# A change to a kernel

A Trainium2 kernel in raw Bass. Each change is traced through the code before it is run; then its result is given, and at the end why.

## The kernel

This version passes the check below.

~~~python
from contextlib import ExitStack
import concourse.bass as bass
from concourse import mybir
P = 128
Q = 32
F32 = mybir.dt.float32
I32 = mybir.dt.int32
ACT = mybir.ActivationFunctionType
ALU = mybir.AluOpType
def dlrm_tower(nc, dense, ids, tables, w_top1, b_top1, w_top2, b_top2, w_top3, out):
    B, D = dense.shape
    F = len(tables)
    NF = F + 1
    H1, H2 = w_top1.shape[1], w_top2.shape[1]
    U = 4
    BLOCKS = B // (U * P)
    BS = U * P
    NG = 4
    NCOL = 28
    CH = NCOL // 4
    TG = 4
    TGROUPS = -(-NF // TG)
    UG = 8
    UNITS = P // (NG * UG)
    N1, N2 = H1 // P, H2 // P
    assert D == P and F < NCOL <= Q and B == BLOCKS * BS
    with ExitStack() as ctx:
        def sb(name, shape, dt=F32):
            return ctx.enter_context(nc.sbuf_tensor(name, shape, dt))
        def psum(name, shape):
            return ctx.enter_context(nc.psum_tensor(name, shape, F32))
        def sem(name):
            return ctx.enter_context(nc.semaphore(name))
        ident = sb("ident", [P, P])
        ids_sb = sb("ids_sb", [P, U, F], I32)
        rows = sb("rows", [P, U, NF, D])
        xt = sb("xt", [P, 2, P, Q])
        dense_t = sb("dense_t", [P, BS])
        feat = sb("feat", [P, CH, BS])
        w1_pairs = sb("w1_pairs", [P, CH, H1])
        w1_dense = sb("w1_dense", [P, 2, H1])
        w1_x = sb("w1_x", [P, H1])
        w2 = sb("w2", [P, N1, H2])
        w3 = sb("w3", [P, N2])
        b1 = sb("b1", [P, N1])
        b2 = sb("b2", [P, N2])
        h1 = sb("h1", [P, N1, BS])
        h2 = sb("h2", [P, N2, BS])
        y = sb("y", [1, B])
        ps_t = [psum(f"ps_t{i}", [P, TG * P]) for i in range(2)]
        ps_g = [psum(f"ps_g{i}", [P, UG, P]) for i in range(2)]
        ps_m = [psum(f"ps_m{i}", [P, BS]) for i in range(2)]
        ident_zero, ident_ready = sem("ident_zero"), sem("ident_ready")
        pads_ready = sem("pads_ready")
        w1_zero, w1_loaded, w1_summed = sem("w1_zero"), sem("w1_loaded"), sem("w1_summed")
        wx_loaded, wr_loaded = sem("wx_loaded"), sem("wr_loaded")
        ids_loaded = [sem(f"ids_loaded{u}") for u in range(U)]
        dense_loaded = [sem(f"dense_loaded{u}") for u in range(U)]
        gathered = [sem(f"gathered{u}") for u in range(U)]
        tiles_begun = sem("tiles_begun")
        slot_free = sem("slot_free")
        t_ready = [sem(f"t_ready{i}") for i in range(2)]
        t_free = [sem(f"t_free{i}") for i in range(2)]
        g_ready = sem("g_ready")
        g_free = [sem(f"g_free{i}") for i in range(2)]
        m_ready = [sem(f"m_ready{i}") for i in range(2)]
        m_free = [sem(f"m_free{i}") for i in range(2)]
        y_stored = sem("y_stored")
        block = ctx.enter_context(nc.Block())
        def pair_row(a, b):
            return D + F + a * (F - 1) - a * (a - 1) // 2 + b - a - 1
        @block.gpsimd
        def _(pool):
            pool.wait_ge(ident_zero, 1)
            nc.gpsimd.affine_select(out=ident[:, :], in_=ident[:, :], compare_op=ALU.not_equal, fill=1.0,
                                    base=0, pattern=[[-1, P]], channel_multiplier=1).then_inc(ident_ready, 1)
            with pool.Fori(0, BLOCKS) as s:
                for u in range(U):
                    pool.wait_ge(ids_loaded[u], 16 * (s + 1))
                    pool.wait_ge(slot_free, U * s + u + 1)
                    pool.sem_inc(tiles_begun, 1)
                    for f in range(F):
                        pool.indirect_dma_start(
                            rows[:, u, f, :], None, tables[f],
                            bass.IndirectOffsetOnAxis(ids_sb[:, u, f:f + 1], 0)).then_inc(gathered[u], 16)
        @block.sync
        def _(sp):
            with sp.Fori(0, BLOCKS) as s:
                for u in range(U):
                    sp.wait_ge(slot_free, U * s + u + 1)
                    sp.dma_start(ids_sb[:, u, :], ids[bass.ds(s * BS + u * P, P), :]).then_inc(ids_loaded[u], 16)
                    sp.dma_start(rows[:, u, F, :], dense[bass.ds(s * BS + u * P, P), :])\
                        .then_inc(dense_loaded[u], 16)
            sp.wait_ge(y_stored, 16 * BLOCKS)
        def move_transposed(eng, copy, parity, s, u):
            for k in range(TGROUPS):
                m = TGROUPS * u + k
                if m % 2 != parity:
                    continue
                n = min(TG, NF - TG * k)
                eng.wait_ge(t_ready[parity], TGROUPS * U // 2 * s + m // 2 + 1)
                src = ps_t[parity][:, 0:n * P].rearrange("p (f b) -> p b f", f=n)
                if k == TGROUPS - 1:
                    copy(dense_t[:, u * P:(u + 1) * P], ps_t[parity][:, (n - 1) * P:n * P])
                copy(xt[:, u % 2, :, TG * k:TG * k + n], src).then_inc(t_free[parity], 1)
        def move_gram(eng, copy, mine, quads, s, u):
            for v in range(UNITS):
                eng.wait_ge(g_ready, UNITS * (U * s + u) + v + 1)
                for q in quads:
                    for j in range(4):
                        src = ps_g[v % 2][Q * q:Q * q + Q, :, q * NCOL:(q + 1) * NCOL]\
                            .rearrange("p i (c j) -> p j i c", j=4)[:, j]
                        b = u * P + v * NG * UG + q
                        dst = feat[Q * j:Q * j + Q, :, b:b + NG * (UG - 1) + 1:NG].rearrange("p c i -> p i c")
                        last = copy(dst, src)
                last.then_inc(g_free[mine], 1)
        @block.vector
        def _(dve):
            nc.vector.memset(ident[:, :], 0.0).then_inc(ident_zero, 1)
            dve.sem_inc(slot_free, U)
            dve.sem_inc(t_free[0], 1)
            dve.sem_inc(g_free[0], 2)
            dve.sem_inc(m_free[1], 1)
            nc.vector.memset(xt[:, :, :, NF:Q], 0.0).then_inc(pads_ready, 1)
            nc.vector.memset(w1_pairs[:, :, :], 0.0).then_inc(w1_zero, 1)
            dve.wait_ge(wx_loaded, 32)
            nc.vector.tensor_tensor(w1_x[:, :], w1_dense[:, 0, :], w1_dense[:, 1, :], ALU.add)\
                .then_inc(w1_summed, 1)
            dve.wait_ge(wr_loaded, 16 * (N1 + N2 + N2 + 1))
            with dve.Fori(0, BLOCKS) as s:
                for u in range(U):
                    move_transposed(dve, nc.vector.tensor_copy, 0, s, u)
                    move_gram(dve, nc.vector.tensor_copy, 0, (0, 1), s, u)
                for k, (dst, bias) in enumerate([(h1[:, 1], b1[:, 1:2]), (h1[:, 3], b1[:, 3:4]),
                                                 (h2[:, 1], b2[:, 1:2])]):
                    dve.wait_ge(m_ready[1], 3 * s + k + 1)
                    nc.vector.tensor_scalar(dst, ps_m[1][:, :], bias, 0.0, ALU.add, ALU.max)\
                        .then_inc(m_free[1], 1)
        @block.scalar
        def _(act):
            act.sem_inc(t_free[1], 1)
            act.sem_inc(g_free[1], 2)
            act.sem_inc(m_free[0], 1)
            act.dma_start(w1_dense[:, 0, :], w_top1[0:D, :]).then_inc(wx_loaded, 16)
            act.dma_start(w1_dense[:, 1, :], w_top1[w_top1.shape[0] - D:, :]).then_inc(wx_loaded, 16)
            act.wait_ge(w1_zero, 1)
            for a in range(F - 1):
                c, j = a // 4, a % 4
                act.dma_start(w1_pairs[Q * j + a + 1:Q * j + F, c, :],
                              w_top1[pair_row(a, a + 1):pair_row(a, F - 1) + 1, :]).then_inc(w1_loaded, 16)
            for j in range(4):
                n = len(range(j, F, 4))
                act.dma_start(w1_pairs[Q * j + F:Q * j + F + 1, 0:n, :],
                              w_top1[D + j:D + F:4, :].unsqueeze(0)).then_inc(w1_loaded, 16)
            act.dma_start(w2[:, :, :], w_top2.rearrange("(k p) n -> p k n", p=P)).then_inc(wr_loaded, 16)
            for k in range(N2):
                act.dma_start(w3[:, k:k + 1], w_top3[k * P:(k + 1) * P, :]).then_inc(wr_loaded, 16)
            for k in range(N1):
                act.dma_start(b1[:, k:k + 1], b_top1[k * P:(k + 1) * P].unsqueeze(1)).then_inc(wr_loaded, 16)
            for k in range(N2):
                act.dma_start(b2[:, k:k + 1], b_top2[k * P:(k + 1) * P].unsqueeze(1)).then_inc(wr_loaded, 16)
            act.wait_ge(wr_loaded, 16 * (N1 + N2 + N2 + 1))
            with act.Fori(0, BLOCKS) as s:
                for u in range(U):
                    move_transposed(act, nc.scalar.copy, 1, s, u)
                    move_gram(act, nc.scalar.copy, 1, (2, 3), s, u)
                for k, (dst, bias) in enumerate([(h1[:, 0], b1[:, 0:1]), (h1[:, 2], b1[:, 2:3]),
                                                 (h2[:, 0], b2[:, 0:1])]):
                    act.wait_ge(m_ready[0], 4 * s + k + 1)
                    nc.scalar.activation(dst, ps_m[0][:, :], ACT.Relu, bias=bias).then_inc(m_free[0], 1)
                act.wait_ge(m_ready[0], 4 * s + 4)
                nc.scalar.copy(y[:, bass.ds(s * BS, BS)], ps_m[0][0:1, :]).then_inc(m_free[0], 1)
                act.wait_ge(m_free[0], 4 * s + 5)
                act.dma_start(out[bass.ds(s * BS, BS), :].rearrange("b o -> o b"),
                              y[:, bass.ds(s * BS, BS)]).then_inc(y_stored, 16)
        @block.tensor
        def _(pe):
            pe.wait_ge(ident_ready, 1)
            pe.wait_ge(pads_ready, 1)
            with pe.Fori(0, BLOCKS) as s:
                for u in range(U):
                    pe.wait_ge(dense_loaded[u], 16 * (s + 1))
                    pe.wait_ge(gathered[u], 16 * F * (s + 1))
                    for k in range(TGROUPS):
                        m = TGROUPS * u + k
                        pe.wait_ge(t_free[m % 2], TGROUPS * U // 2 * s + m // 2 + 1)
                        for i in range(min(TG, NF - TG * k)):
                            last = nc.tensor.transpose(ps_t[m % 2][:, i * P:(i + 1) * P],
                                                       rows[:, u, TG * k + i, :], ident[:, :])
                        last.then_inc(t_ready[m % 2], 1)
                    for i in range(2):
                        pe.wait_ge(t_free[i], TGROUPS * U // 2 * s + (TGROUPS * (u + 1) + 1 - i) // 2 + 1)
                    for v in range(UNITS):
                        for i in range(2):
                            pe.wait_ge(g_free[i], UNITS * U * s + UNITS * u + v + 1)
                        for i in range(UG):
                            b = (v * UG + i) * NG
                            last = nc.tensor.matmul(
                                ps_g[v % 2][:, i, 0:NG * NCOL],
                                xt[:, u % 2, b:b + NG, :],
                                xt[:, u % 2, b:b + NG, 0:NCOL], start=True, stop=True)
                            if v == 0 and i == 0:
                                last.then_inc(slot_free, 1)
                        last.then_inc(g_ready, 1)
                pe.wait_ge(w1_summed, 1)
                pe.wait_ge(w1_loaded, 16 * (F - 1 + 4))
                pe.wait_ge(wr_loaded, 16 * (N1 + N2 + N2 + 1))
                for i in range(2):
                    pe.wait_ge(g_free[i], UNITS * U * (s + 1) + 2)
                for n in range(N1):
                    per = 4 if n % 2 == 0 else 3
                    pe.wait_ge(m_free[n % 2], per * s + n // 2 + 1)
                    nc.tensor.matmul(ps_m[n % 2][:, :], w1_x[:, n * P:(n + 1) * P], dense_t[:, :],
                                     start=True, stop=False)
                    for c in range(CH):
                        last = nc.tensor.matmul(ps_m[n % 2][:, :], w1_pairs[:, c, n * P:(n + 1) * P],
                                                feat[:, c, :], start=False, stop=(c == CH - 1))
                    last.then_inc(m_ready[n % 2], 1)
                for i in range(2):
                    pe.wait_ge(m_free[i], (4 - i) * s + 3)
                for n in range(N2):
                    for k in range(N1):
                        last = nc.tensor.matmul(ps_m[n][:, :], w2[:, k, n * P:(n + 1) * P], h1[:, k, :],
                                                start=(k == 0), stop=(k == N1 - 1))
                    last.then_inc(m_ready[n], 1)
                for i in range(2):
                    pe.wait_ge(m_free[i], (4 - i) * s + 4)
                for k in range(N2):
                    last = nc.tensor.matmul(ps_m[0][0:1, :], w3[:, k:k + 1], h2[:, k, :],
                                            start=(k == 0), stop=(k == N2 - 1))
                last.then_inc(m_ready[0], 1)
_TABLES = 26
_INS = (["r_dense_features", "ids"] + [f"tbl_{f}" for f in range(_TABLES)]
        + ["W_top1", "b_top1", "W_top2", "b_top2", "W_top3"])
def kernel(**inputs):
    import numpy as np
    import concourse.bacc as bacc
    from concourse.bass_utils import run_bass_kernel_spmd
    nc = bacc.Bacc("TRN2", target_bir_lowering=False, num_devices=1)
    arrays, ap = {}, {}
    for name in _INS:
        a = np.ascontiguousarray(inputs[name])
        arrays[f"in_{name}"] = a
        ap[name] = nc.dram_tensor(f"in_{name}", a.shape, mybir.dt.from_np(a.dtype), kind="ExternalInput").ap()
    out = nc.dram_tensor("out_y", (inputs["ids"].shape[0], 1), F32, kind="ExternalOutput").ap()
    dlrm_tower(nc, ap["r_dense_features"], ap["ids"], [ap[f"tbl_{f}"] for f in range(_TABLES)],
               ap["W_top1"], ap["b_top1"], ap["W_top2"], ap["b_top2"], ap["W_top3"], out)
    r = run_bass_kernel_spmd(nc, [arrays], core_ids=[0])
    return r.results[0]["out_y"]
~~~

## The check

Each version is built for the chip and then run in the instruction-level simulator with its race detector on. The run must end, and the outputs must be finite and agree with the reference within bounds. A version can fail by a data race, a semaphore race, a deadlock, NaN or inf, wrong values, a read of memory that it has not written, or a refusal by the build. The simulator fills memory that was never written with NaN and refuses most reads of bytes that still belong to an earlier tile. The race detector takes semaphore waits and drains, with what follows from them, as order. Queue order serves between TensorE's matmuls and transposes, except in the row-tile case below; on another engine it does not order a compute instruction's write after an earlier compute instruction's read, whatever the distance. It also counts as data races, when nothing orders them, two engines on one PSUM bank and 32-partition quadrant, reads included; two matmuls from different row tiles of one tiling mode into one bank and quadrant; and two Pool instructions in which different Q7 cores both read or both write the same 16 partitions, the cores being counted from each operand's start partition. A wait on an engine's compute instruction covers its earlier compute instructions. Most reads of SBUF or PSUM bytes last written under another tensor's name are refused, padding included.

## Change 1, to the kernel above

~~~diff
--- before.py
+++ after.py
@@ -4,26 +4,47 @@
 P = 128
 Q = 32
 F32 = mybir.dt.float32
+F32R = mybir.dt.float32r
 I32 = mybir.dt.int32
 ACT = mybir.ActivationFunctionType
 ALU = mybir.AluOpType
-def dlrm_tower(nc, dense, ids, tables, w_top1, b_top1, w_top2, b_top2, w_top3, out):
+PICKED = (2, 3, 17, 18, 19, 21)
+def runs(fields):
+    out = []
+    for at, f in enumerate(fields):
+        if out and out[-1][1] + out[-1][2] == f:
+            out[-1][2] += 1
+        else:
+            out.append([at, f, 1])
+    return out
+def dlrm_tower(nc, dense, ids, ids_t, tables, w_top1, b_top1, w_top2, b_top2, w_top3, out):
     B, D = dense.shape
     F = len(tables)
     NF = F + 1
     H1, H2 = w_top1.shape[1], w_top2.shape[1]
     U = 4
-    BLOCKS = B // (U * P)
     BS = U * P
+    BLOCKS = B // BS
     NG = 4
     NCOL = 28
     CH = NCOL // 4
-    TG = 4
-    TGROUPS = -(-NF // TG)
     UG = 8
     UNITS = P // (NG * UG)
     N1, N2 = H1 // P, H2 // P
-    assert D == P and F < NCOL <= Q and B == BLOCKS * BS
+    turned = [f for f in range(NF) if f not in PICKED]
+    TG = 4
+    TGROUPS = -(-len(turned) // TG)
+    NT = TGROUPS * U // 2
+    NP = len(PICKED)
+    V = tables[PICKED[0]].shape[0]
+    VC = 8
+    VP = V // VC
+    RING = 4
+    lots = [list(range(-(-NP * u // U), -(-NP * (u + 1) // U))) for u in range(U)]
+    OH = [len(range(i, NP, 2)) for i in range(2)]
+    PER = [OH[0] + 4, OH[1] + 3]
+    assert all(tables[f].shape[0] == V for f in PICKED) and V == VC * VP and VP <= P and VC % RING == 0
+    assert D == P and F < NCOL <= Q and B == BLOCKS * BS and TGROUPS * U % 2 == 0 and BLOCKS > 1
     with ExitStack() as ctx:
         def sb(name, shape, dt=F32):
             return ctx.enter_context(nc.sbuf_tensor(name, shape, dt))
@@ -32,9 +53,17 @@
         def sem(name):
             return ctx.enter_context(nc.semaphore(name))
         ident = sb("ident", [P, P])
-        ids_sb = sb("ids_sb", [P, U, F], I32)
-        rows = sb("rows", [P, U, NF, D])
-        xt = sb("xt", [P, 2, P, Q])
+        ids_sb = sb("ids_sb", [P, B // P, F], I32)
+        ids_now = sb("ids_now", [P, U, F], I32)
+        rows = sb("rows", [P, U, len(turned), D])
+        xt = sb("xt", [P, P, Q])
+        looked = sb("looked", [P, 2, NP, BS])
+        raw = sb("raw", [VP, 2, VC, D])
+        tbl_hi = sb("tbl_hi", [VP, 2, VC, D], F32R)
+        tbl_lo = sb("tbl_lo", [VP, 2, VC, D], F32R)
+        ids_row = sb("ids_row", [P, 2, BS], I32)
+        onehot = sb("onehot", [VP, RING, BS], F32R)
+        row_no = sb("row_no", [P, VC])
         dense_t = sb("dense_t", [P, BS])
         feat = sb("feat", [P, CH, BS])
         w1_pairs = sb("w1_pairs", [P, CH, H1])
@@ -51,14 +80,21 @@
         ps_g = [psum(f"ps_g{i}", [P, UG, P]) for i in range(2)]
         ps_m = [psum(f"ps_m{i}", [P, BS]) for i in range(2)]
         ident_zero, ident_ready = sem("ident_zero"), sem("ident_ready")
+        row_no_ready = sem("row_no_ready")
         pads_ready = sem("pads_ready")
         w1_zero, w1_loaded, w1_summed = sem("w1_zero"), sem("w1_loaded"), sem("w1_summed")
         wx_loaded, wr_loaded = sem("wx_loaded"), sem("wr_loaded")
-        ids_loaded = [sem(f"ids_loaded{u}") for u in range(U)]
+        ids_loaded, ids_copied = sem("ids_loaded"), sem("ids_copied")
+        tiles_begun = sem("tiles_begun")
         dense_loaded = [sem(f"dense_loaded{u}") for u in range(U)]
         gathered = [sem(f"gathered{u}") for u in range(U)]
-        tiles_begun = sem("tiles_begun")
         slot_free = sem("slot_free")
+        raw_loaded = [sem(f"raw_loaded{i}") for i in range(2)]
+        hi_ready, lo_ready = sem("hi_ready"), sem("lo_ready")
+        ids_ready = sem("ids_ready")
+        onehot_ready = sem("onehot_ready")
+        onehot_begun = sem("onehot_begun")
+        filled = sem("filled")
         t_ready = [sem(f"t_ready{i}") for i in range(2)]
         t_free = [sem(f"t_free{i}") for i in range(2)]
         g_ready = sem("g_ready")
@@ -69,40 +105,62 @@
         block = ctx.enter_context(nc.Block())
         def pair_row(a, b):
             return D + F + a * (F - 1) - a * (a - 1) // 2 + b - a - 1
+        def m_base(i, s):
+            return PER[i] * s + OH[i]
+        def before(k):
+            return 2 if k >= 2 else k + NP - max(x for x in range(NP) if x % 2 == k % 2)
         @block.gpsimd
         def _(pool):
             pool.wait_ge(ident_zero, 1)
             nc.gpsimd.affine_select(out=ident[:, :], in_=ident[:, :], compare_op=ALU.not_equal, fill=1.0,
                                     base=0, pattern=[[-1, P]], channel_multiplier=1).then_inc(ident_ready, 1)
+            nc.gpsimd.iota(row_no[:, :], pattern=[[1, VC]], base=0, channel_multiplier=VC,
+                           allow_small_or_imprecise_dtypes=True).then_inc(row_no_ready, 1)
+            pool.wait_ge(ids_loaded, 16)
             with pool.Fori(0, BLOCKS) as s:
                 for u in range(U):
-                    pool.wait_ge(ids_loaded[u], 16 * (s + 1))
                     pool.wait_ge(slot_free, U * s + u + 1)
+                    nc.gpsimd.tensor_copy(ids_now[:, u, :], ids_sb[:, U * s + u, :]).then_inc(ids_copied, 1)
+                    pool.wait_ge(ids_copied, U * s + u + 1)
                     pool.sem_inc(tiles_begun, 1)
-                    for f in range(F):
+                    for at, f in enumerate(turned[:-1]):
                         pool.indirect_dma_start(
-                            rows[:, u, f, :], None, tables[f],
-                            bass.IndirectOffsetOnAxis(ids_sb[:, u, f:f + 1], 0)).then_inc(gathered[u], 16)
+                            rows[:, u, at, :], None, tables[f],
+                            bass.IndirectOffsetOnAxis(ids_now[:, u, f:f + 1], 0)).then_inc(gathered[u], 16)
         @block.sync
         def _(sp):
-            with sp.Fori(0, BLOCKS) as s:
-                for u in range(U):
-                    sp.wait_ge(slot_free, U * s + u + 1)
-                    sp.dma_start(ids_sb[:, u, :], ids[bass.ds(s * BS + u * P, P), :]).then_inc(ids_loaded[u], 16)
-                    sp.dma_start(rows[:, u, F, :], dense[bass.ds(s * BS + u * P, P), :])\
-                        .then_inc(dense_loaded[u], 16)
+            def load_lookup(blk, k, first=False):
+                b, f = k % 2, PICKED[k]
+                if not (first and k < 2):
+                    sp.wait_ge(onehot_ready, VC * (NP * blk + k - before(k) + 1))
+                src = tables[f].rearrange("(p c) d -> p c d", c=VC)
+                most = VP // 16 * 16
+                sp.dma_start(raw[0:most, b], src[0:most]).then_inc(raw_loaded[b], 16)
+                sp.dma_start(raw[most:VP, b], src[most:VP]).then_inc(raw_loaded[b], 16)
+                sp.dma_start(ids_row[:, b, :], ids_t[f:f + 1, bass.ds(blk * BS, BS)].broadcast_to([P, BS]))\
+                    .then_inc(raw_loaded[b], 16)
+            sp.dma_start(ids_sb[:, :, :], ids.rearrange("(t p) f -> p t f", p=P)).then_inc(ids_loaded, 16)
+            for k in range(NP):
+                load_lookup(0, k, first=True)
+            with sp.Fori(0, BLOCKS - 1) as s:
+                for k in range(NP):
+                    load_lookup(s + 1, k)
             sp.wait_ge(y_stored, 16 * BLOCKS)
         def move_transposed(eng, copy, parity, s, u):
             for k in range(TGROUPS):
                 m = TGROUPS * u + k
                 if m % 2 != parity:
                     continue
-                n = min(TG, NF - TG * k)
-                eng.wait_ge(t_ready[parity], TGROUPS * U // 2 * s + m // 2 + 1)
-                src = ps_t[parity][:, 0:n * P].rearrange("p (f b) -> p b f", f=n)
-                if k == TGROUPS - 1:
-                    copy(dense_t[:, u * P:(u + 1) * P], ps_t[parity][:, (n - 1) * P:n * P])
-                copy(xt[:, u % 2, :, TG * k:TG * k + n], src).then_inc(t_free[parity], 1)
+                group = turned[TG * k:TG * k + TG]
+                bank = ps_t[parity]
+                eng.wait_ge(t_ready[parity], NT * s + m // 2 + 1)
+                if F in group:
+                    at = group.index(F)
+                    copy(dense_t[:, u * P:(u + 1) * P], bank[:, at * P:(at + 1) * P])
+                for at, f, n in runs(group):
+                    last = copy(xt[:, :, f:f + n],
+                                bank[:, at * P:(at + n) * P].rearrange("p (f b) -> p b f", f=n))
+                last.then_inc(t_free[parity], 1)
         def move_gram(eng, copy, mine, quads, s, u):
             for v in range(UNITS):
                 eng.wait_ge(g_ready, UNITS * (U * s + u) + v + 1)
@@ -114,33 +172,99 @@
                         dst = feat[Q * j:Q * j + Q, :, b:b + NG * (UG - 1) + 1:NG].rearrange("p c i -> p i c")
                         last = copy(dst, src)
                 last.then_inc(g_free[mine], 1)
+        def move_looked(eng, copy, i, blk, base, ks):
+            for k in ks:
+                if k % 2 == i:
+                    eng.wait_ge(m_ready[i], base + k // 2 + 1)
+                    copy(looked[:, blk % 2, k, :], ps_m[i][:, :]).then_inc(m_free[i], 1)
         @block.vector
         def _(dve):
+            def make_onehots(blk, base, ks):
+                for k in ks:
+                    r, b = NP * blk + k, k % 2
+                    dve.wait_ge(hi_ready, r + 1)
+                    nc.vector.tensor_tensor(tbl_lo[:, b], raw[:, b], tbl_hi[:, b].bitcast(F32), ALU.subtract)\
+                        .then_inc(lo_ready, 1)
+                    dve.wait_ge(ids_ready, r + 1)
+                    for c in range(VC):
+                        dve.wait_ge(onehot_begun, VC * r + c + 1)
+                        nc.vector.tensor_scalar(onehot[:, c % RING, :], ps_t[b][0:VP, :], row_no[0:VP, c:c + 1],
+                                                None, ALU.is_equal).then_inc(onehot_ready, 1)
+                move_looked(dve, nc.vector.tensor_copy, 1, blk, base, ks)
+            def block_steps(s, look):
+                for u in range(U):
+                    move_transposed(dve, nc.vector.tensor_copy, 0, s, u)
+                    if look:
+                        make_onehots(s + 1, m_base(1, s), lots[u])
+                    move_gram(dve, nc.vector.tensor_copy, 0, (0, 1), s, u)
+                at = m_base(1, s) + (OH[1] if look else 0)
+                for k, (dst, bias) in enumerate([(h1[:, 1], b1[:, 1:2]), (h1[:, 3], b1[:, 3:4]),
+                                                 (h2[:, 1], b2[:, 1:2])]):
+                    dve.wait_ge(m_ready[1], at + k + 1)
+                    nc.vector.tensor_scalar(dst, ps_m[1][:, :], bias, 0.0, ALU.add, ALU.max)\
+                        .then_inc(m_free[1], 1)
             nc.vector.memset(ident[:, :], 0.0).then_inc(ident_zero, 1)
             dve.sem_inc(slot_free, U)
             dve.sem_inc(t_free[0], 1)
             dve.sem_inc(g_free[0], 2)
             dve.sem_inc(m_free[1], 1)
-            nc.vector.memset(xt[:, :, :, NF:Q], 0.0).then_inc(pads_ready, 1)
+            dve.sem_inc(onehot_begun, RING - 1)
+            nc.vector.memset(xt[:, :, NF:Q], 0.0).then_inc(pads_ready, 1)
             nc.vector.memset(w1_pairs[:, :, :], 0.0).then_inc(w1_zero, 1)
+            dve.wait_ge(row_no_ready, 1)
+            make_onehots(0, 0, range(NP))
             dve.wait_ge(wx_loaded, 32)
             nc.vector.tensor_tensor(w1_x[:, :], w1_dense[:, 0, :], w1_dense[:, 1, :], ALU.add)\
                 .then_inc(w1_summed, 1)
             dve.wait_ge(wr_loaded, 16 * (N1 + N2 + N2 + 1))
-            with dve.Fori(0, BLOCKS) as s:
-                for u in range(U):
-                    move_transposed(dve, nc.vector.tensor_copy, 0, s, u)
-                    move_gram(dve, nc.vector.tensor_copy, 0, (0, 1), s, u)
-                for k, (dst, bias) in enumerate([(h1[:, 1], b1[:, 1:2]), (h1[:, 3], b1[:, 3:4]),
-                                                 (h2[:, 1], b2[:, 1:2])]):
-                    dve.wait_ge(m_ready[1], 3 * s + k + 1)
-                    nc.vector.tensor_scalar(dst, ps_m[1][:, :], bias, 0.0, ALU.add, ALU.max)\
-                        .then_inc(m_free[1], 1)
+            with dve.Fori(0, BLOCKS - 1) as s:
+                block_steps(s, True)
+            block_steps(BLOCKS - 1, False)
         @block.scalar
         def _(act):
+            def block_steps(s, look):
+                for u in range(U):
+                    move_transposed(act, nc.scalar.copy, 1, s, u)
+                    for i in range(2):
+                        act.wait_ge(m_free[i], m_base(i, s) + 1)
+                    for at, f, n in runs(PICKED):
+                        last = nc.scalar.copy(xt[:, :, f:f + n],
+                                              looked[:, s % 2, at:at + n, u * P:(u + 1) * P]
+                                              .rearrange("p f b -> p b f"))
+                    last.then_inc(filled, 1)
+                    if look:
+                        split_tables(s, u)
+                    move_gram(act, nc.scalar.copy, 1, (2, 3), s, u)
+                    if look:
+                        act.dma_start(rows[:, u, len(turned) - 1, :],
+                                      dense[bass.ds((s + 1) * BS + u * P, P), :]).then_inc(dense_loaded[u], 16)
+                at = m_base(0, s) + (OH[0] if look else 0)
+                for k, (dst, bias) in enumerate([(h1[:, 0], b1[:, 0:1]), (h1[:, 2], b1[:, 2:3]),
+                                                 (h2[:, 0], b2[:, 0:1])]):
+                    act.wait_ge(m_ready[0], at + k + 1)
+                    nc.scalar.activation(dst, ps_m[0][:, :], ACT.Relu, bias=bias).then_inc(m_free[0], 1)
+                act.wait_ge(m_ready[0], at + 4)
+                nc.scalar.copy(y[:, bass.ds(s * BS, BS)], ps_m[0][0:1, :]).then_inc(m_free[0], 1)
+                act.wait_ge(m_free[0], at + 5)
+                act.dma_start(out[bass.ds(s * BS, BS), :].rearrange("b o -> o b"),
+                              y[:, bass.ds(s * BS, BS)]).then_inc(y_stored, 16)
+            def split_tables(s, u):
+                done = [NT * s + len([m for m in range(TGROUPS * (u + 1)) if m % 2 == i]) + 1 for i in range(2)]
+                for k in lots[u]:
+                    b = k % 2
+                    act.wait_ge(raw_loaded[b], 48 * (OH[b] * (s + 1) + k // 2 + 1))
+                    act.wait_ge(m_ready[b], m_base(b, s) + k // 2)
+                    nc.scalar.copy(tbl_hi[:, b], raw[:, b]).then_inc(hi_ready, 1)
+                    act.wait_ge(t_free[b], done[b])
+                    act.wait_ge(onehot_ready, VC * (NP * (s + 1) + k - before(k) + 1))
+                    nc.scalar.copy(ps_t[b][:, :], ids_row[:, b, :]).then_inc(ids_ready, 1)
+                move_looked(act, nc.scalar.copy, 0, s + 1, m_base(0, s), lots[u])
             act.sem_inc(t_free[1], 1)
             act.sem_inc(g_free[1], 2)
             act.sem_inc(m_free[0], 1)
+            for u in range(U):
+                act.dma_start(rows[:, u, len(turned) - 1, :], dense[u * P:(u + 1) * P, :])\
+                    .then_inc(dense_loaded[u], 16)
             act.dma_start(w1_dense[:, 0, :], w_top1[0:D, :]).then_inc(wx_loaded, 16)
             act.dma_start(w1_dense[:, 1, :], w_top1[w_top1.shape[0] - D:, :]).then_inc(wx_loaded, 16)
             act.wait_ge(w1_zero, 1)
@@ -159,76 +283,98 @@
                 act.dma_start(b1[:, k:k + 1], b_top1[k * P:(k + 1) * P].unsqueeze(1)).then_inc(wr_loaded, 16)
             for k in range(N2):
                 act.dma_start(b2[:, k:k + 1], b_top2[k * P:(k + 1) * P].unsqueeze(1)).then_inc(wr_loaded, 16)
+            for k in range(NP):
+                b = k % 2
+                act.wait_ge(raw_loaded[b], 48 * (k // 2 + 1))
+                if k >= 2:
+                    act.wait_ge(m_ready[b], k // 2)
+                nc.scalar.copy(tbl_hi[:, b], raw[:, b]).then_inc(hi_ready, 1)
+                if k >= 2:
+                    act.wait_ge(onehot_ready, VC * (k - 1))
+                nc.scalar.copy(ps_t[b][:, :], ids_row[:, b, :]).then_inc(ids_ready, 1)
+                if k % 2 and k > 0:
+                    move_looked(act, nc.scalar.copy, 0, 0, 0, [k - 1])
+            if NP % 2:
+                move_looked(act, nc.scalar.copy, 0, 0, 0, [NP - 1])
             act.wait_ge(wr_loaded, 16 * (N1 + N2 + N2 + 1))
-            with act.Fori(0, BLOCKS) as s:
-                for u in range(U):
-                    move_transposed(act, nc.scalar.copy, 1, s, u)
-                    move_gram(act, nc.scalar.copy, 1, (2, 3), s, u)
-                for k, (dst, bias) in enumerate([(h1[:, 0], b1[:, 0:1]), (h1[:, 2], b1[:, 2:3]),
-                                                 (h2[:, 0], b2[:, 0:1])]):
-                    act.wait_ge(m_ready[0], 4 * s + k + 1)
-                    nc.scalar.activation(dst, ps_m[0][:, :], ACT.Relu, bias=bias).then_inc(m_free[0], 1)
-                act.wait_ge(m_ready[0], 4 * s + 4)
-                nc.scalar.copy(y[:, bass.ds(s * BS, BS)], ps_m[0][0:1, :]).then_inc(m_free[0], 1)
-                act.wait_ge(m_free[0], 4 * s + 5)
-                act.dma_start(out[bass.ds(s * BS, BS), :].rearrange("b o -> o b"),
-                              y[:, bass.ds(s * BS, BS)]).then_inc(y_stored, 16)
+            with act.Fori(0, BLOCKS - 1) as s:
+                block_steps(s, True)
+            block_steps(BLOCKS - 1, False)
         @block.tensor
         def _(pe):
-            pe.wait_ge(ident_ready, 1)
-            pe.wait_ge(pads_ready, 1)
-            with pe.Fori(0, BLOCKS) as s:
+            def look_up(blk, base, ks):
+                for k in ks:
+                    r, b = NP * blk + k, k % 2
+                    pe.wait_ge(m_free[b], base[b] + k // 2 + 1)
+                    pe.wait_ge(hi_ready, r + 1)
+                    pe.wait_ge(lo_ready, r + 1)
+                    for c in range(VC):
+                        pe.wait_ge(onehot_ready, VC * r + c + 1)
+                        nc.tensor.matmul(ps_m[b][:, :], tbl_hi[:, b, c, :], onehot[:, c % RING, :],
+                                         start=(c == 0), stop=False).then_inc(onehot_begun, 1)
+                        last = nc.tensor.matmul(ps_m[b][:, :], tbl_lo[:, b, c, :], onehot[:, c % RING, :],
+                                                start=False, stop=(c == VC - 1))
+                    last.then_inc(m_ready[b], 1)
+            def block_steps(s, look):
                 for u in range(U):
                     pe.wait_ge(dense_loaded[u], 16 * (s + 1))
-                    pe.wait_ge(gathered[u], 16 * F * (s + 1))
+                    pe.wait_ge(gathered[u], 16 * (len(turned) - 1) * (s + 1))
                     for k in range(TGROUPS):
                         m = TGROUPS * u + k
-                        pe.wait_ge(t_free[m % 2], TGROUPS * U // 2 * s + m // 2 + 1)
-                        for i in range(min(TG, NF - TG * k)):
+                        pe.wait_ge(t_free[m % 2], NT * s + m // 2 + 1)
+                        for i in range(min(TG, len(turned) - TG * k)):
                             last = nc.tensor.transpose(ps_t[m % 2][:, i * P:(i + 1) * P],
                                                        rows[:, u, TG * k + i, :], ident[:, :])
                         last.then_inc(t_ready[m % 2], 1)
+                    if look:
+                        look_up(s + 1, [m_base(i, s) for i in range(2)], lots[u])
                     for i in range(2):
-                        pe.wait_ge(t_free[i], TGROUPS * U // 2 * s + (TGROUPS * (u + 1) + 1 - i) // 2 + 1)
+                        pe.wait_ge(t_free[i], NT * s + (TGROUPS * (u + 1) + 1 - i) // 2 + 1)
+                    pe.wait_ge(filled, U * s + u + 1)
                     for v in range(UNITS):
                         for i in range(2):
                             pe.wait_ge(g_free[i], UNITS * U * s + UNITS * u + v + 1)
                         for i in range(UG):
                             b = (v * UG + i) * NG
-                            last = nc.tensor.matmul(
-                                ps_g[v % 2][:, i, 0:NG * NCOL],
-                                xt[:, u % 2, b:b + NG, :],
-                                xt[:, u % 2, b:b + NG, 0:NCOL], start=True, stop=True)
+                            last = nc.tensor.matmul(ps_g[v % 2][:, i, 0:NG * NCOL], xt[:, b:b + NG, :],
+                                                    xt[:, b:b + NG, 0:NCOL], start=True, stop=True)
                             if v == 0 and i == 0:
                                 last.then_inc(slot_free, 1)
                         last.then_inc(g_ready, 1)
-                pe.wait_ge(w1_summed, 1)
-                pe.wait_ge(w1_loaded, 16 * (F - 1 + 4))
-                pe.wait_ge(wr_loaded, 16 * (N1 + N2 + N2 + 1))
                 for i in range(2):
                     pe.wait_ge(g_free[i], UNITS * U * (s + 1) + 2)
+                at = [m_base(i, s) + (OH[i] if look else 0) for i in range(2)]
                 for n in range(N1):
-                    per = 4 if n % 2 == 0 else 3
-                    pe.wait_ge(m_free[n % 2], per * s + n // 2 + 1)
-                    nc.tensor.matmul(ps_m[n % 2][:, :], w1_x[:, n * P:(n + 1) * P], dense_t[:, :],
+                    i = n % 2
+                    pe.wait_ge(m_free[i], at[i] + n // 2 + 1)
+                    nc.tensor.matmul(ps_m[i][:, :], w1_x[:, n * P:(n + 1) * P], dense_t[:, :],
                                      start=True, stop=False)
                     for c in range(CH):
-                        last = nc.tensor.matmul(ps_m[n % 2][:, :], w1_pairs[:, c, n * P:(n + 1) * P],
+                        last = nc.tensor.matmul(ps_m[i][:, :], w1_pairs[:, c, n * P:(n + 1) * P],
                                                 feat[:, c, :], start=False, stop=(c == CH - 1))
-                    last.then_inc(m_ready[n % 2], 1)
+                    last.then_inc(m_ready[i], 1)
                 for i in range(2):
-                    pe.wait_ge(m_free[i], (4 - i) * s + 3)
+                    pe.wait_ge(m_free[i], at[i] + 3)
                 for n in range(N2):
                     for k in range(N1):
                         last = nc.tensor.matmul(ps_m[n][:, :], w2[:, k, n * P:(n + 1) * P], h1[:, k, :],
                                                 start=(k == 0), stop=(k == N1 - 1))
                     last.then_inc(m_ready[n], 1)
                 for i in range(2):
-                    pe.wait_ge(m_free[i], (4 - i) * s + 4)
+                    pe.wait_ge(m_free[i], at[i] + 4)
                 for k in range(N2):
                     last = nc.tensor.matmul(ps_m[0][0:1, :], w3[:, k:k + 1], h2[:, k, :],
                                             start=(k == 0), stop=(k == N2 - 1))
                 last.then_inc(m_ready[0], 1)
+            look_up(0, [0, 0], range(NP))
+            pe.wait_ge(ident_ready, 1)
+            pe.wait_ge(pads_ready, 1)
+            pe.wait_ge(w1_summed, 1)
+            pe.wait_ge(w1_loaded, 16 * (F - 1 + 4))
+            pe.wait_ge(wr_loaded, 16 * (N1 + N2 + N2 + 1))
+            with pe.Fori(0, BLOCKS - 1) as s:
+                block_steps(s, True)
+            block_steps(BLOCKS - 1, False)
 _TABLES = 26
 _INS = (["r_dense_features", "ids"] + [f"tbl_{f}" for f in range(_TABLES)]
         + ["W_top1", "b_top1", "W_top2", "b_top2", "W_top3"])
@@ -237,13 +383,14 @@
     import concourse.bacc as bacc
     from concourse.bass_utils import run_bass_kernel_spmd
     nc = bacc.Bacc("TRN2", target_bir_lowering=False, num_devices=1)
+    given = {name: np.ascontiguousarray(inputs[name]) for name in _INS}
+    given["ids_t"] = np.ascontiguousarray(given["ids"].T)
     arrays, ap = {}, {}
-    for name in _INS:
-        a = np.ascontiguousarray(inputs[name])
+    for name, a in given.items():
         arrays[f"in_{name}"] = a
         ap[name] = nc.dram_tensor(f"in_{name}", a.shape, mybir.dt.from_np(a.dtype), kind="ExternalInput").ap()
-    out = nc.dram_tensor("out_y", (inputs["ids"].shape[0], 1), F32, kind="ExternalOutput").ap()
-    dlrm_tower(nc, ap["r_dense_features"], ap["ids"], [ap[f"tbl_{f}"] for f in range(_TABLES)],
+    out = nc.dram_tensor("out_y", (given["ids"].shape[0], 1), F32, kind="ExternalOutput").ap()
+    dlrm_tower(nc, ap["r_dense_features"], ap["ids"], ap["ids_t"], [ap[f"tbl_{f}"] for f in range(_TABLES)],
                ap["W_top1"], ap["b_top1"], ap["W_top2"], ap["b_top2"], ap["W_top3"], out)
     r = run_bass_kernel_spmd(nc, [arrays], core_ids=[0])
     return r.results[0]["out_y"]
~~~

### Trace

1. The diff, in order.
- Helpers: adds `F32R`, `PICKED` (six fields), `runs` and the `ids_t` argument.
- Constants: `turned` has 27 - 6 = 21 fields, so `TGROUPS` = 6 and `NT` = 12. `NP` = 6, `VC` = 8, `RING` = 4, `OH` = [3, 3], `PER` = [7, 6], `lots` = [0,1], [2], [3,4], [5].
- SBUF: `rows` and `xt` shrink. New are `ids_now`, `looked`, `raw`, `tbl_hi`, `tbl_lo`, `ids_row`, `onehot` and `row_no`; `ids_sb` holds all ids.
- Semaphores: new are `row_no_ready`, `ids_copied`, `raw_loaded[2]`, `hi_ready`, `lo_ready`, `ids_ready`, `onehot_ready`, `onehot_begun` and `filled`.
- Pool: iota, one copy of ids per tile, and 20 gathers per tile.
- SP: loads all ids, then tables and id rows by lookup.
- `move_transposed` writes runs of fields into the single `xt`.
- DVE: `make_onehots`, `move_looked` for parity 1, and the last block peeled.
- ACT: copies `looked` into `xt`, splits tables, places ids in `ps_t`, loads dense rows.
- PE: `look_up` into `ps_m`, once for block 0 ahead of the loop and then per tile.
- Host: passes `ids_t`.

2. Space. PSUM tensors are unchanged: `ps_t` two banks, `ps_g` four, `ps_m` two, eight in all. With H1 = 512 and H2 = 256, as the indices `h1[:, 3]` and `h2[:, 1]` imply, the fixed SBUF tensors sum to about 175,072 bytes. `y` and `ids_sb` add 4·B and B/128·104 bytes. The Trainium skill's SBUF page gives about 208 KiB usable, so this fits for B up to about 7,800. B is not printed; at 4096 there are many KiB left.

3. Operands of the lookup. `src` is `"(p c) d -> p c d"` with c=8, so table row 8p+c sits at partition p. The iota has multiplier 8 and step 1, so `row_no[p, c]` = 8p+c. ACT writes `ids_row` as fp32 into `ps_t[b]`, a 4-byte PSUM write; DVE compares one PSUM tensor with a [VP, 1] scalar. Both matmul operands are float32r, with `tbl_lo` taking what `tbl_hi` rounds away. Each bank group opens with `start=(c == 0)` and is finished before the next on that bank. The values agree.

4. Does SP overwrite `raw` too early? `before(0)` = 0+6-4 = 2, `before(1)` = 1+6-5 = 2, and all others are 2. Lookup r therefore waits for `onehot_ready` at 8(r-1), meaning all one-hots of lookup r-2. DVE made those after `lo_ready` r-2 and after waits on `hi_ready` and `ids_ready`, so both readers of `raw` and the reader of `ids_row` are done. `raw_loaded[b]` takes 48 per lookup, and ACT waits for the full 48 multiples before DVE can advance. Closed.

5. Is the one-hot ring safe? One-hot n = 8r+c waits for `onehot_begun` at n+1, of which `RING - 1` = 3 is seeded. It needs n-2 completed hi matmuls, indices 0 to n-3. The lo matmul of n-4 precedes hi n-3 on PE, and the TensorE skill page says matmuls complete in program order. Slot n%4 is free by then, so the overwrite is ordered. The same count means DVE can be only three one-hots ahead of PE's hi matmuls.

6. Can the prologue run to its end? ACT seeds `m_free[0]` with 1 and DVE seeds `m_free[1]` with 1. PE runs `look_up(0, [0, 0], range(NP))`, whose gate is `pe.wait_ge(m_free[b], base[b] + k // 2 + 1)`.
- k=0 needs `m_free[0]` ≥ 1, seeded.
- k=1 needs `m_free[1]` ≥ 1, seeded.
- k=2 needs `m_free[0]` ≥ 2. ACT, in its prologue, calls `move_looked(act, nc.scalar.copy, 0, 0, 0, [k - 1])` after k=1, which copies k=0 and increments `m_free[0]`. Met.
- k=3 needs `m_free[1]` ≥ 2.

7. Who raises `m_free[1]` to 2? The ACT calls of `move_looked` pass i=0 and touch only `m_free[0]`. The others are DVE's `move_looked(dve, nc.vector.tensor_copy, 1, blk, base, ks)` and the ReLU steps of `block_steps`, which come later on DVE. In `make_onehots` that call stands at the indentation of `for k in ks:`, not inside it. With `ks = range(NP)`, it starts only after the one-hots of all six lookups are issued.

8. Can DVE issue all six first? Lookup 3 has n = 24 to 31.
- n=24 waits for 25: 3 + 22 hi matmuls, available.
- n=25 waits for 26: 3 + 23, available.
- n=26 waits for 27: 3 + 24, available once lookup 2 is complete.
- n=27 waits for 28: 3 + 25, which needs hi matmul 24, the first of lookup 3.

Hi matmul 24 is behind PE's wait on `m_free[1]` ≥ 2. That value needs DVE's `move_looked`, which is behind n=27 and lookups 4 and 5. DVE waits on PE and PE waits on DVE.

9. Could another engine break the cycle? ACT at k=3 needs `raw_loaded[1]` ≥ 96, `m_ready[1]` ≥ 1 and `onehot_ready` ≥ 16, all reached. It then performs the hi copy and the id copy and can move k=2, none of which touches `m_free[1]`. At k=4 it needs `m_ready[0]` ≥ 2 and `onehot_ready` ≥ 24, also reached; at k=5 it needs `m_ready[1]` ≥ 2 and stops. SP and Pool never increment `m_free` or `onehot_begun`. Nothing releases it.

10. Remaining places, briefly. In the loop the lots are [0,1], [2], [3,4], [5], each with at most one odd lookup, so `move_looked` comes before the next odd one and that form does not close this cycle. The `ids_now` overwrite waits for `slot_free`, which follows PE's wait on `gathered[u]`. Dense row reloads follow ACT's `g_ready` waits, which come after PE's transposes. ACT's first ids copies into `ps_t` precede any transpose, and PE reaches the transposes only after `look_up(0, ...)`. In the prologue `tbl_hi` is rewritten after `m_ready[b]` of the lookup before it.

11. Weighing. The accesses before the stop are ordered by steps 4 and 5, and no operand looks illegal. The cycle in steps 7 and 8 depends on counts alone, not on timing, and lies ahead of the first block and any output. The forecast is that the run stops in the prologue: DVE waits for `onehot_begun` ≥ 28 and PE for `m_free[1]` ≥ 2.

Verdict before the run: it deadlocks (chance of passing: 3 in 100).

### Result

The version deadlocked.

~~~text
DeadlockException: Deadlock detected!
simulate(): machine quiescent with 11 timeline(s) still parked — deadlock:
  Core 0: DVE waits for PE, PE waits for DVE.
  The program has branches, so an instruction said to be still to come may never run.
  Core 0: DVE is stuck at I-542 (TensorScalarPtr, kernel.py:191): onehot_begun (Sem127) is 27 and must be >= 28. PE I-2218 (Matmult, kernel.py:313) would add 1, but comes 2 instructions after I-2216, where PE is stuck; 71 more instructions would add to it.
  Core 0: PE is stuck at I-2216 (EventSemaphore, just before kernel.py:313): m_free1 (Sem139) is 1 and must be >= 2. DVE I-590 (TensorCopy, kernel.py:179) would add 1, but comes 25 instructions after I-542, where DVE is stuck; 11 more instructions would add to it.
  Core 0: SP is stuck at I-377 (DMACopy, kernel.py:138): onehot_ready (Sem126) is 27 and must be >= 32. DVE I-542 (TensorScalarPtr, kernel.py:191) would add 1, but DVE is stuck at it; 68 more instructions would add to it.
  Core 0: ACT is stuck at I-1391 (EventSemaphore,
~~~

## Trying a fix

Steps 7 and 8 found this cycle: DVE at `onehot_begun` 27, needing 28, is one-hot n=27; PE at `m_free1` 1, needing 2, is lookup 3. The copy of lookup 1 must precede the one-hots of lookup 3, so `move_looked` belongs inside `for k in ks:`.

~~~diff
--- before.py
+++ after.py
@@ -191,5 +191,5 @@
                         nc.vector.tensor_scalar(onehot[:, c % RING, :], ps_t[b][0:VP, :], row_no[0:VP, c:c + 1],
                                                 None, ALU.is_equal).then_inc(onehot_ready, 1)
-                move_looked(dve, nc.vector.tensor_copy, 1, blk, base, ks)
+                    move_looked(dve, nc.vector.tensor_copy, 1, blk, base, [k])
             def block_steps(s, look):
                 for u in range(U):
~~~

DVE now copies lookup 1 out and raises `m_free[1]` to 2 before the one-hots of lookup 2. Its wait on `m_ready[1]` needs only one-hots already made. In the lot [3, 4] the copy of 3 now precedes the one-hots of 4, and PE can finish 3 without them. Counts and space are unchanged. The loop, the last block and the float32r values have not yet run, so a hidden fault is the main risk. Chance of passing: 86 in 100.

The patched version passed the check.

The pass confirms the cycle is gone, in the simulator and not on a chip. Counting corrects "must precede the one-hots of lookup 3": n=24 to 26 may come before the copy, and only n=27 and those after it have to follow it. Nor had float32r values "not yet run": the 24 hi matmuls of lookups 0 to 2 used them, uncompared. The patch cures the fault but gives up overlap: DVE starts lookup 2 after lookup 1 finishes, and lookup 4 after lookup 3 in the loop; mending the prologue call alone would spare the latter.

## Why change 1 failed

Two engines stop for good when the increment that each waits for stands behind the other's own wait and no other engine supplies it; the order of the calls in the code decides that. Before the change, DVE drained `ps_m[1]` on `m_ready[1]` alone, with no one-hot ring in between. A chip would hang too, since these are plain semaphore waits; the Trainium skill's page on debugging hangs names an unsatisfiable set of waits as a cause (not run).

The trace in hindsight. The forecast was right, and steps 6 to 8 decided it.

Step 9 has one slip: "at k=5 it needs `m_ready[1]` ≥ 2 and stops". ACT's first wait at k=5 is `raw_loaded[b]` ≥ 48·3 = 144. That stands at 96, because SP is held before lookup 5 by `onehot_ready` ≥ 32. The `m_ready[1]` wait comes later and is unmet as well, so ACT stops at k=5 either way and the cycle is unaffected.

The patched version's pass settles the doubts on space, operands and values in steps 2 and 3, for the tested shapes.

To carry over. When an engine produces items through a ring and also drains the consumer's results, count how many items the ring and the accumulator banks let it issue before its first drain. If its program order puts more items than that ahead of the drain, it waits for the consumer while the consumer waits for the drain.
